# A change to a kernel

A Trainium2 kernel in raw Bass. Each change is traced through the code before it is run; then its result is given, and at the end why.

## The inputs

From the reference program:

~~~python
kernel_name = 'mk_gnn_resnorm_d2_gnn_r32_c5f608'
~~~

The reference program's inputs, by name, type and shape:

~~~text
x: float32 [10000, 512]
src: int32 [5000]
dst: int32 [5000]
edge_attr_512: float32 [5000, 512]
L0_gnn_W: float32 [512, 512]
L0_gnn_b: float32 [512]
L1_gnn_Wq: float32 [512, 512]
L1_gnn_bq: float32 [512]
L1_gnn_Wr: float32 [512, 1536]
L1_gnn_br: float32 [512]
L1_gnn_Wk: float32 [512, 512]
L1_gnn_bk: float32 [512]
L1_gnn_Wv: float32 [512, 512]
L1_gnn_bv: float32 [512]
L1_gnn_Wo: float32 [512, 512]
L1_gnn_bo: float32 [512]
L1_gnn_gamma: float32 [512]
L1_gnn_beta: float32 [512]
~~~

## The kernel

This version passes the check below. Parts that the changes do not touch are left out, as marked.

~~~python
from contextlib import ExitStack
import concourse.bass as bass
from concourse import mybir
F32 = mybir.dt.float32
F32R = mybir.dt.float32r
BF16 = mybir.dt.bfloat16
I32 = mybir.dt.int32
ALU = mybir.AluOpType
ACT = mybir.ActivationFunctionType
AX = mybir.AxisListType
P = 128
N = 10000
E = 5000
D = 512
H = 8
K = D // P
NT = -(-N // P)
# ... lines 18 to 20 left out
BE = 2 * P
NB = EP // BE
# ... lines 23 to 27 left out
WR_EDGE, W0, WR_SRC, WR_DST, WQ, WK, WV, WO = range(8)
# ... lines 29 to 32 left out
HOMES = 12
def wait(eng, sem, count):
    if isinstance(count, int) and count <= 0:
        return
    eng.wait_ge(sem, count)
# ... lines 38 to 49 left out
    for first, last in zip(bounds, bounds[1:]):
# ... lines 51 to 55 left out
def load_x1(nc, g, i):
    n = min(4, NT - 4 * i)
    to = g.x1_homes[i % HOMES][:, 0:n * D].rearrange("p (t d) -> p t d", t=n)
    nc.sync.dma_start(to, g.x1_table[4 * i * P:(4 * i + n) * P, :].rearrange("(t p) d -> p t d", p=P)).then_inc((g.node_in + g.x1_out)[i % HOMES], 16)
class Shared:
    pass
def gnn_kernel(nc, x, dst_in, src_in, eid_in, ea, weights, br, bv, rows, out):
# ... lines 63 to 74 left out
    g.x1_table = dram("x1_table", [NP, D], F32)
    g.coef_table = dram("coef_table", [NB, H, 2 * BE], F32)
    g.msg_table = dram("msg_table", [EP + P, D], F32)
    with ExitStack() as whole:
# ... lines 79 to 84 left out
        g.ps = banks(whole, "ps")
# ... lines 86 to 88 left out
        g.node_in = [sem(f"node_rows_in{s}") for s in range(8)]
# ... lines 90 to 125 left out
        g.over_hi = sb(whole, "rows_over_w_hi", [P, NW, K * D])
        g.over_lo = sb(whole, "rows_over_w_lo", [P, NW, K * D])
# ... lines 128 to 130 left out
        g.ones = sb(whole, "ones", [P, P])
        g.eps = sb(whole, "eps", [P, 1])
# ... lines 133 to 145 left out
        def w(half, slot, k, lo=0, n=D):
            return half[:, slot, k * D + lo:k * D + lo + n]
        def product(pe, to, left, right, first, last, onto=False):
# ... lines 149 to 151 left out
        g.acc_x = sb(whole, "acc_x", [P, D])
        g.acc_xx = sb(whole, "acc_xx", [P, D])
        g.sum_y = sb(whole, "sum_y", [P, D])
        g.sum_xx = sb(whole, "sum_xx", [P, D])
        g.sb, g.sem, g.banks, g.w, g.product = sb, sem, banks, w, product
        g.w_half, g.load_half = w_half, load_half
        with ExitStack() as front:
# ... lines 159 to 166 left out
            node = node_stage(nc, g)
# ... lines 168 to 200 left out
def prologue_stage(nc, g):
    sb, sem = g.sb, g.sem
    R = 4
# ... lines 204 to 206 left out
    with ExitStack() as ctx:
# ... lines 208 to 224 left out
        ps = g.ps
# ... lines 226 to 238 left out
        x_in = g.x_in = [sem(f"x_rows_and_dinv_in{s}") for s in range(R)]
# ... lines 240 to 261 left out
    def sync_program(sp):
# ... lines 263 to 276 left out
        for to, of in ((g.sdst, g.dst_in), (g.ssrc, g.src_in), (g.seid, g.eid_in)):
# ... lines 278 to 282 left out
        for i, (of, o) in enumerate(((g.sdst, 0), (g.ssrc, 0), (g.seid, 0), (g.sdst, 1))):
# ... lines 284 to 359 left out
    def scalar_program(act):
# ... lines 361 to 423 left out
        for j in range(NB + 1):
            one, two = first_and_second(j)
            next_one, next_two = first_and_second(j + 1)
            if j == NB:
                first, second, third, fourth = ahead(j)
# ... lines 429 to 453 left out
    def gpsimd_program(pool):
        def rows_of(table, to, t, i):
# ... lines 456 to 503 left out
    def tensor_program(pe):
# ... lines 505 to 509 left out
        def edge_part(t):
# ... lines 511 to 514 left out
            for k in range(K):
# ... lines 516 to 518 left out
                mm = g.product(pe, ps_r[t % 2][:], [h[:, t % R, k, :] for h in (ea_hi, ea_lo)],
# ... lines 520 to 542 left out
        for t in range(ET):
            mm = pe.matmul(ps_back[0][:, 0:NT], ix.hot_low[:, t, :], ix.hot_high[:, t, :], start=t == 0, stop=t == ET - 1)
# ... lines 545 to 562 left out
        for j in range(NB + 1):
            one, two = first_and_second(j)
            next_one, next_two = first_and_second(j + 1)
            if j == NB:
                first, second, third, fourth = ahead(j)
# ... lines 568 to 723 left out
def node_stage(nc, g):
    sb, sem = g.sb, g.sem
    with ExitStack() as ctx:
        RX = 8
        RS = 4
        RY = 4
# ... lines 730 to 735 left out
        x1 = sb(ctx, "node_x1", [P, RY, D])
        stats = sb(ctx, "node_stats", [P, RY, 6])
        mv = sb(ctx, "node_mv", [P, RY, 4])
        root = sb(ctx, "node_root", [P, RY, 1])
        ps = g.ps
        ps_t, ps_o = ps[0:2], ps[4:8]
# ... lines 742 to 751 left out
        x_in, rn_in = g.node_in, g.sum_in
# ... lines 753 to 761 left out
    def sync_program(sp):
        def load_later(i):
            g.load_half(sp, g.w_half(g.over_lo, i + EARLY), i + EARLY).then_inc(later_in, 16)
        def step(j, s, on):
            if isinstance(j, int) and j == 11:
                load_later(0)
            if s == 0 and not (isinstance(j, int) and (j < FIRST_PIECE or j + 8 >= AFTER_PIECES)):
                sp.wait_ge(later_in, (j - FIRST_PIECE) * 2 + 16)
                load_later((j - FIRST_PIECE) // 8 + 1)
            if on(0) and not (isinstance(j, int) and j < RX):
                wait(sp, y_ok, j - RX + 1)
                sp.dma_start(xr[:, s, :], g.x[bass.ds(j * P, P), :]).then_inc(x_in[s], 16)
            if on(10):
                q = (s - 10) % RY
                sp.wait_ge(x1_ok, j - 9)
                sp.dma_start(g.x1_table[bass.ds((j - 10) * P, P), :], x1[:, q, :]).then_inc(x1_out[q], 16)
        sweep(sp, NT, 10, 8, 16, step)
        sp.wait_ge(b_in, 64)
        for s in range(RY):
            sp.wait_ge(x1_out[s], 16 * ((NT - 1 - s) // RY + 1))
# ... lines 782 to 794 left out
        for acc in (g.acc_x, g.acc_xx, g.sum_y, g.sum_xx):
# ... lines 796 to 877 left out
    def tensor_program(pe):
# ... lines 879 to 883 left out
        def step(j, s, on):
            if on(5):
                q = (s - 5) % 2
                to = ps_o[(s - 5) % 4][:]
                pe.wait_ge(lo_ok, j - 4)
                pe.wait_ge(seed_ok, j - 4)
                for k in range(K):
                    mm = g.product(pe, to, [h[:, q, k, :] for h in (g_hi, g_lo)],
# ... lines 892 to 903 left out
    return sync_program, scalar_program, gpsimd_program, tensor_program, vector_program
def edge_stage(nc, g):
    sb, sem = g.sb, g.sem
    SN = 4
    with ExitStack() as ctx:
# ... lines 909 to 911 left out
        again = sb(ctx, "dst_rows_again", [P, 2, D])
        vt = sb(ctx, "v_turned", [P, 2, K, BE])
        both = sb(ctx, "dst_rows_and_msg", [P, 2, D])
        k_rows = sb(ctx, "k_rows", [P, 2, D])
        expo = sb(ctx, "expo", [H, 2, BE])
        total = sb(ctx, "total", [H, 2, BE + 1])
# ... lines 918 to 925 left out
        node = sb(ctx, "node_rows", [P, SN, D])
        bq_row = sb(ctx, "bq_row", [P, D])
        bk_row = g.bk_row
        ps = g.ps
        ps_r, ps_qk, ps_t, ps_o = ps[0:2], ps[2:4], ps[4:6], ps[6:8]
        def scores(b):
            bank = ps_t[1] if isinstance(b, int) and b == NB - 1 else ps_o[1]
            return bank[0:H, 0:BE]
        xt = [h[:, W0, :].rearrange("p (o k e) -> p o k e", o=2, k=K) for h in (g.w_hi, g.w_lo)]
# ... lines 935 to 948 left out
        q_mm, q_ok, k_mm, k_ok = sem("q_product"), sem("q_rows_ok"), sem("k_product"), sem("k_rows_ok")
        v_mm, v_ok = sem("v_product"), sem("v_ok")
        qk_ok, score_ok, a_t = sem("qk_multiplied"), sem("score_ok"), sem("score_turned")
        gap_ok, exp_ok, cp_ok = sem("gaps_ok"), sem("exp_ok"), sem("coef_ok")
        cp_out, coef_in = sem("coef_stored"), sem("coef_in")
        mul_ok, scan_ok, s_hi, s_lo = sem("v_weighted"), sem("v_summed"), sem("sum_high"), sem("sum_low")
        o_mm, u_ok, m_added, uu_ok, uu_added, xx_ok, xx_added = (sem(n) for n in (
            "o_product", "dst_rows_and_msg_ok", "msg_added", "sums_squared", "sum_squares_added", "dst_rows_squared", "dst_squares_added"))
# ... lines 957 to 963 stand in the diff
        mine = sem("edge_vector_step")
        MINE = 5
        coef_wide = sem("coef_wide")
        Z = NB - 1
        pick = part[0:H, 0, 0, :].rearrange("h (k p) -> h k p", k=K)
        wide = ps_t + ps_r
        late = [again, rows[:, :, 0, :], rows[:, :, 1, :]]
# ... lines 971 to 976 stand in the diff
            return LAST if isinstance(i, int) and i == NT - 1 else P
    def sync_program(sp):
        sp.dma_start(bq_row[:], g.rows[1:2, :].to_broadcast([P, D])).then_inc(const_in, 16)
        def step(j, s, on):
            if on(4):
                for q in range(2):
                    sp.wait_ge(u_ok, 2 * (j - 4) + q + 1)
                    sp.dma_start(g.msg_table[bass.ds((j - 4) * BE + q * P, P), :], both[:, q, :]).then_inc(u_out[q], 16)
# ... lines 985 to 990 left out
            if on(2):
# ... lines 992 to 996 left out
                for half in range(2):
                    of = c.rearrange("(k two) n -> two k n", two=2)[half:half + 1, :, :]
                    sp.dma_start(coef[half * 64:(half + 1) * 64, :, :, :].rearrange("p k c e -> p k (c e)"),
                                 of.to_broadcast([64, K, 2 * BE])).then_inc(coef_in, 16)
            if on(1):
                wait(sp, sq_added, SN * (j - 1))
                for q in range(SN):
                    i = (j - 1) * SN + q
                    if isinstance(i, int) and i >= NT:
                        continue
                    sp.dma_start(node[:, q, :], g.x1_table[bass.ds(i * P, P), :]).then_inc(node_in, 16)
        sweep(sp, NB, 4, 2, 6, step, tail=False)
        def store_u(b):
            for q in range(2):
                sp.wait_ge(u_ok, 2 * b + q + 1)
                sp.dma_start(g.msg_table[b * BE + q * P:b * BE + (q + 1) * P, :], late_u[max(b - Z + 2, 0)][:, q, :]).then_inc(u_out[q], 16)
        store_u(Z - 3)
        sp.wait_ge(r_mm, 2 * NB)
        for i in range(4):
            load_x1(nc, g, i)
        sp.wait_ge(scan_ok, K * (Z - 1))
# ... lines 1018 to 1034 stand in the diff
            sp.wait_ge(u_out[q], 16 * NB)
    def gpsimd_program(pool):
        def gather(j, s, q):
            t = 2 * j + q
            first = isinstance(j, int) and j < 2
            if not (isinstance(j, int) and j == 0):
                if q == 0 and not first:
                    pool.wait_ge(part_in[(s - 1) % 2], 2 * landed(j, s, 1, 2))
                pool.wait_ge(turned, 4 * (j - 1) + 3 + q)
            if not first:
                nc.gpsimd.tensor_copy(idx[:, q, :], g.edge_idx[:, bass.ds(t, 1), 0:3].rearrange("p t c -> p (t c)")).then_inc(idx_ok, 1)
                wait_alone(pool, idx_ok, t - 3, g.passed)
            for o in range(2):
                at = g.edge_idx[:, t, 1 + o:2 + o] if first else idx[:, q, 1 + o:2 + o]
                nc.gpsimd.indirect_dma_start(out=rows[:, q, o, :], out_offset=None, in_=g.x1_table,
                                             in_offset=bass.IndirectOffsetOnAxis(ap=at, axis=0)).then_inc(rows_in[q], 16)
        def gather_part(j, s, q):
            first = isinstance(j, int) and j < 2
            if q == 0 and not first:
                wait_alone(pool, r_turned, 2 * (j - 1), g.passed)
            at = g.edge_idx[:, 2 * j + q, 0:1] if first else idx[:, q, 0:1]
            nc.gpsimd.indirect_dma_start(out=part[:, s, q, :], out_offset=None, in_=g.edge_part,
                                         in_offset=bass.IndirectOffsetOnAxis(ap=at, axis=0)).then_inc(part_in[s], 16)
        for r, out in enumerate(g.x1_out):
# ... lines 1059 to 1063 left out
        nc.gpsimd.memset(total[:, :, 0:1], 0.0).then_inc(init_ok, 1)
        def weigh(b):
            for q in range(2):
                pool.wait_ge(k_ok, 2 * b + q + 1)
                nc.gpsimd.tensor_tensor(k_rows[:, q, :], k_rows[:, q, :], q_rows[:, q, :], ALU.mult).then_inc(qk_ok, 1)
        def step(j, s, on):
# ... lines 1070 to 1075 left out
            if on(2):
                weigh(j - 2)
                pool.wait_ge(node_in, 16 * nodes_up_to(j - 2))
                for q in range(SN):
                    i = (j - 2) * SN + q
                    wait(pool, x_added, i)
                    r = slice(0, n_nodes(i))
                    nc.gpsimd.tensor_tensor(g.acc_x[r, :], g.acc_x[r, :], node[r, q, :], ALU.add).then_inc(x_added, 1)
            if on(4):
                for q in range(2):
                    t = 2 * (j - 4) + q
                    pool.wait_ge(xx_ok, t + 1)
                    wait(pool, xx_added, t)
                    nc.gpsimd.tensor_tensor(g.sum_xx[:], g.sum_xx[:], again[:, q, :], ALU.add).then_inc(xx_added, 1)
            if on(3):
                for q in range(2):
                    t = 2 * (j - 3) + q
                    wait(pool, xx_added, t - 1)
                    nc.gpsimd.tensor_copy(idx2[:, q, :], g.edge_idx[:, bass.ds(t, 1), 2]).then_inc(again_idx, 1)
                    wait_alone(pool, again_idx, t + 1, g.passed)
                    nc.gpsimd.indirect_dma_start(out=again[:, q, :], out_offset=None, in_=g.x1_table,
                                                 in_offset=bass.IndirectOffsetOnAxis(ap=idx2[:, q, :], axis=0)).then_inc(again_in[q], 16)
        sweep(pool, NB, 4, 2, 6, step, tail=False)
        def add_nodes(b):
            pool.wait_ge(node_in, 16 * nodes_up_to(b))
            for i in range(SN * b, nodes_up_to(b)):
                pool.wait_ge(x_added, i)
                n = slice(0, n_nodes(i))
                nc.gpsimd.tensor_tensor(g.acc_x[n, :], g.acc_x[n, :], node[n, i - SN * b, :], ALU.add).then_inc(x_added, 1)
        def take_node_squares(b, dst_squares):
            for i in range(SN * b, nodes_up_to(b)):
                pool.wait_ge(sq_ok, i + 1)
                pool.wait_ge(sq_added, i)
# ... lines 1109 to 1124 stand in the diff
                if i == 0:
                    pool.wait_ge(xx_added, t - 1)
                elif i == 1:
                    pool.wait_ge(turned, 4 * NB)
                nc.gpsimd.indirect_dma_start(out=late[i][:, q, :], out_offset=None, in_=g.x1_table,
                                             in_offset=bass.IndirectOffsetOnAxis(ap=g.edge_idx[:, t, 2:3], axis=0)).then_inc(late_in[i][0][q], 16)
        pool.wait_ge(r_turned, 2 * (NB - 1))
        nc.gpsimd.affine_select(out=pick, in_=g.ones[0:H, :].unsqueeze(1).to_broadcast([H, K, P]), compare_op=ALU.is_ge, fill=0.0, base=0,
                                pattern=[[P, K], [1, P]], channel_multiplier=-(D // H)).then_inc(init_ok, 1)
        pool.wait_ge(init_ok, 4)
        nc.gpsimd.affine_select(out=pick, in_=pick, compare_op=ALU.is_ge, fill=0.0, base=D // H - 1,
# ... lines 1136 to 1144 stand in the diff
                act.wait_ge(r_mm, 2 * j) if o == 0 else act.wait_ge(q_mm, 2 * j)
            for q in range(2):
                act.wait_ge(turned, 4 * j + 2 * o + q + 1)
                nc.scalar.copy(xt[0][:, o, :, q * P:(q + 1) * P], ps_t[q][:].rearrange("p (k e) -> p k e", k=K)).then_inc(x_hi, 1)
        def r_high(b):
            for q in range(2):
                act.wait_ge(r_turned, 2 * b + q + 1)
                nc.scalar.copy(rt[0][:, :, q * P:(q + 1) * P], ps_r[q][:].rearrange("p (k e) -> p k e", k=K)).then_inc(r_hi, 1)
        def step(j, s, on):
            if on(4):
                for q in range(2):
                    t = 2 * (j - 4) + q
                    act.wait_ge(m_added, t + 1)
                    nc.scalar.activation(ps_o[q][:], both[:, q, :], ACT.Square).then_inc(uu_ok, 1)
                    nc.scalar.activation(again[:, q, :], again[:, q, :], ACT.Square).then_inc(xx_ok, 1)
            if on(3):
                act.wait_ge(scan_ok, K * (j - 3) + K)
                wait(act, o_mm, 2 * (j - 3))
                nc.scalar.copy(st[0], vt[:, (s - 3) % 2, :, :]).then_inc(s_hi, 1)
# ... lines 1164 to 1167 left out
            if on(2):
                act.wait_ge(gap_ok, j - 1)
                nc.scalar.activation(expo[:], expo[:], ACT.Exp, scale=float(D // H) ** -0.5).then_inc(exp_ok, 1)
                for q in range(SN):
                    i = (j - 2) * SN + q
                    act.wait_ge(x_added, i + 1)
                    r = slice(0, n_nodes(i))
                    nc.scalar.activation(node[r, q, :], node[r, q, :], ACT.Square).then_inc(sq_ok, 1)
            if on(0):
                high(j, 1)
            if on(1):
                act.wait_ge(v_mm, j)
                if isinstance(j, int) and j == 1:
                    act.wait_ge(bias_step, BIASES)
                wait(act, s_lo, j - 2)
# ... lines 1183 to 1193 stand in the diff
        def node_squares(b):
            for i in range(SN * b, nodes_up_to(b)):
                act.wait_ge(x_added, i + 1)
                n = slice(0, n_nodes(i))
                nc.scalar.activation(node[n, i - SN * b, :], node[n, i - SN * b, :], ACT.Square).then_inc(sq_ok, 1)
        def sum_high(b):
# ... lines 1200 to 1206 stand in the diff
        sum_high(Z - 2)
        exponents(Z)
        act.wait_ge(v_mm, NB)
# ... lines 1210 to 1223 stand in the diff
            for q in range(2):
                dve.wait_ge(x_hi, 4 * j + 2 * o + q + 1)
                v.tensor_tensor(xt[1][:, o, :, q * P:(q + 1) * P], ps_t[q][:].rearrange("p (k e) -> p k e", k=K),
                                xt[0][:, o, :, q * P:(q + 1) * P].bitcast(F32), ALU.subtract).then_inc(x_lo, 1)
        def maxima(b, s):
# ... lines 1229 to 1231 left out
            v.tensor_scalar(st0, goes_b[:, s, :], 1.0, -START, ALU.subtract, ALU.mult).then_inc(mine, 1)
# ... lines 1233 to 1239 left out
            v.tensor_tensor(expo[:, 0, :], expo[:, 0, :], m[:, 1:], ALU.subtract)
            v.tensor_tensor(expo[:, 1, :], scores(b), m[:, 1:], ALU.subtract).then_inc(gap_ok, 1)
        def coefficients(b, s):
            z = total[:, s, :]
# ... lines 1244 to 1246 left out
            v.tensor_copy(total[:, 1 - s, 0:1], z[:, BE:BE + 1])
# ... lines 1248 to 1251 left out
        def weigh_v(b, s):
            dve.wait_ge(coef_in, 32 * b + 32)
# ... lines 1254 to 1266 left out
        def sum_low(b, s):
            dve.wait_ge(s_hi, b + 1)
            v.tensor_tensor(st[1], vt[:, s, :, :], st[0].bitcast(F32), ALU.subtract).then_inc(s_lo, 1)
        def add_q(b, q):
            dve.wait_ge(q_mm, 2 * b + q + 1)
            wait(dve, qk_ok, 2 * (b - 1) + q + 1)
            v.tensor_tensor(q_rows[:, q, :], ps_qk[q][:], bq_row[:], ALU.add).then_inc(q_ok, 1)
        def add_k(b, q):
            dve.wait_ge(k_mm, 2 * b + q + 1)
            v.tensor_tensor(k_rows[:, q, :], ps_qk[q][:], bk_row[:], ALU.add).then_inc(k_ok, 1)
        def sum_scores(b, q):
            dve.wait_ge(qk_ok, 2 * b + q + 1)
            wait(dve, a_t, b)
            v.tensor_reduce(score[:, q, :], k_rows[:, q, :].rearrange("p (h d) -> p h d", h=H), AX.X, ALU.add).then_inc(score_ok, 1)
# ... lines 1281 to 1298 left out
        def step(j, s, on):
# ... lines 1300 to 1341 left out
            if on(2):
                for q in range(SN):
# ... lines 1344 to 1348 left out
                    rows_of = slice(0, n_nodes(i))
                    v.tensor_tensor(g.acc_xx[rows_of, :], g.acc_xx[rows_of, :], node[rows_of, q, :], ALU.add).then_inc(sq_added, 1)
        sweep(dve, NB, 4, 2, 6, step, tail=False)
        def add_rows(b, q, o, rows_of, rows_sem, rows_count, to):
            t = 2 * b + q
            dve.wait_ge(o_mm, t + 1)
            dve.wait_ge(rows_sem[q], rows_count)
            if to is k_rows:
                dve.wait_ge(score_ok, 2 * NB)
            else:
                dve.wait_ge(u_out[q], 16 * b)
                dve.wait_ge(uu_ok, t - 1)
            v.scalar_tensor_tensor(to[:, q, :], o[q][:], g.is_last[:, t:t + 1], rows_of[:, q, :], ALU.mult, ALU.add).then_inc(u_ok, 1)
# ... lines 1362 to 1365 left out
        def add_sum_squares(b, q, o):
            t = 2 * b + q
            dve.wait_ge(uu_added, t)
            dve.wait_ge(uu_ok, t + 1)
            v.tensor_tensor(g.acc_xx[:], g.acc_xx[:], o[q][:], ALU.add).then_inc(uu_added, 1)
        def late_rows(i, q):
            add_rows(Z - 2 + i, q, late_o[i], late[i], late_in[i][0], late_in[i][1], late_u[i])
            add_messages(Z - 2 + i, q, late_o[i])
        for q in range(2):
            add_k(Z - 1, q)
        for q in range(2):
            add_rows(Z - 3, q, ps_o, again, again_in, 16 * (Z - 2), both)
            add_messages(Z - 3, q, ps_o)
        for q in range(2):
            sum_scores(Z - 1, q)
        dve.wait_ge(sq_added, SN * (Z - 1))
        for q in range(2):
            add_sum_squares(Z - 3, q, ps_o)
# ... lines 1384 to 1397 left out
        for q in range(2):
            dve.wait_ge(k_ok, 2 * Z + q + 1)
            v.tensor_tensor(k_rows[:, q, :], k_rows[:, q, :], q_rows[:, q, :], ALU.mult).then_inc(qk_ok, 1)
# ... lines 1401 to 1409 left out
        late_rows(0, 0)
        sum_low(Z - 1, (Z - 1) % 2)
        late_rows(0, 1)
        for q in range(2):
            add_sum_squares(Z - 2, q, late_o[0])
        def last_low(m):
            dve.wait_ge(s_hi, Z + m + 1)
            v.tensor_tensor(rt[1][:, m, :], vt[:, Z % 2, m, :], rt[0][:, m, :].bitcast(F32), ALU.subtract).then_inc(s_lo, 1)
        dve.wait_ge(v_ok, K * NB)
        dve.wait_ge(mul_ok, 2 * Z)
        for m in range(K):
            to = vt[:, Z % 2, m, :]
            dve.wait_ge(coef_wide, m + 1)
            v.tensor_tensor(to, to, wide[m][:, BE:], ALU.mult).then_inc(mul_ok, 1)
            dve.wait_ge(mul_ok, 2 * Z + m + 1)
            v.tensor_tensor_scan(to, wide[m][:, 0:BE], to, carry[:, m:m + 1], ALU.mult, ALU.add).then_inc(scan_ok, 1)
# ... lines 1426 to 1440 stand in the diff
                i = 4 * j + 2 * o + q
                pe.wait_ge(rows_in[q], 32 * j + 32)
                wait(pe, x_lo, i - 1)
# ... lines 1444 to 1446 left out
        def by_columns(slots, parts, ms):
            n = len(slots) * K
            for m in ms:
                for i in range(n):
                    slot, k = slots[i // K], i % K
                    mm = g.product(pe, two(ps_r)[m // 2][:, m % 2, :], [g.w(h, slot, k, m * P, P) for h in (g.w_hi, g.w_lo)],
                                   parts(i // K, k), i == 0, i == n - 1)
            return mm
        def by_rows(to, left, slot):
            for k in range(K):
                mm = g.product(pe, to, left(k), [g.w(h, slot, k) for h in (g.w_hi, g.w_lo)], k == 0, k == K - 1)
            return mm
        def sources(b, q):
            for i in range(2 * K):
                o, k = i // K, i % K
                mm = g.product(pe, ps_r[q][:], [h[:, o, k, q * P:(q + 1) * P] for h in xt],
                               [g.w(h, (WR_SRC, WR_DST)[o], k) for h in (g.w_hi, g.w_lo)], i == 0, i == 2 * K - 1)
            mm.then_inc(r_mm, 1)
# ... lines 1465 to 1470 left out
        def turn_scores(b):
            pe.wait_ge(score_ok, 2 * b + 2)
            if not (isinstance(b, int) and b == Z):
                wait(pe, uu_added, 2 * b - 2)
# ... lines 1475 to 1477 left out
        def messages(b, q):
            wait(pe, uu_added, 2 * (b - 1) + q + 1)
# ... lines 1480 to 1483 left out
            by_rows(ps_o[q][:], lambda k: [h[:, k, q * P:(q + 1) * P] for h in st], WO).then_inc(o_mm, 1)
        def keys(b, q):
            pe.wait_ge(q_ok, 2 * b + q + 1)
            by_rows(ps_qk[q][:], lambda k: [h[:, k, q * P:(q + 1) * P] for h in rt], WK).then_inc(k_mm, 1)
        def queries(b, q):
            wait(pe, k_ok, 2 * (b - 1) + q + 1)
            by_rows(ps_qk[q][:], lambda k: [h[:, 1, k, q * P:(q + 1) * P] for h in xt], WQ).then_inc(q_mm, 1)
        def left_r(o, k):
            return [h[:, k, :] for h in rt]
        def step(j, s, on):
            if isinstance(j, int) and j == 0:
                pe.wait_ge(bias_step, BIAS_SPLIT)
                by_rows(ps_qk[0][:], lambda k: [h[:, k, 0:P] for h in rt], WK).then_inc(bias_step, 1)
                for m in range(K):
                    for k in range(K):
                        mm = g.product(pe, two(ps_r)[m // 2][:, m % 2, 0:P], [g.w(h, WV, k, m * P, P) for h in (g.w_hi, g.w_lo)],
# ... lines 1500 to 1523 left out
            if on(1):
                pe.wait_ge(r_lo, 2 * j)
                by_columns([WV], left_r, range(K)).then_inc(v_mm, 1)
                for q in range(2):
                    keys(j - 1, q)
        sweep(pe, NB, 3, 2, 6, step, tail=False)
# ... lines 1530 to 1542 left out
        by_columns([WV], left_r, range(2, K)).then_inc(v_mm, 1)
# ... lines 1544 to 1553 left out
        for q in range(2):
            by_rows(late_o[1][q][:], lambda k: [h[:, k, q * P:(q + 1) * P] for h in st], WO).then_inc(o_mm, 1)
        pe.wait_ge(uu_added, 2 * (Z - 1))
        for k in range(K):
            pe.wait_ge(s_lo, Z + k + 1)
            for q in range(2):
                mm = g.product(pe, late_o[2][q][:], [h[:, k, q * P:(q + 1) * P] for h in rt], [g.w(h, WO, k) for h in (g.w_hi, g.w_lo)], k == 0, k == K - 1)
                if k == K - 1:
                    mm.then_inc(o_mm, 1)
    return sync_program, scalar_program, gpsimd_program, tensor_program, vector_program
def finish_stage(nc, g):
    sb, sem = g.sb, g.sem
# ... lines 1566 to 1572 stand in the diff
    with ExitStack() as ctx:
        more = sb(ctx, "fin_x1_more", [P, HOMES - 8, K * D])
        consts = sb(ctx, "fin_consts", [P, 3, K])
        mean = sb(ctx, "fin_mean", [P, K])
# ... lines 1577 to 1579 left out
        lo = sb(ctx, "fin_factor_lo", [P, 2, K])
        lo_turned = sb(ctx, "fin_shift_lo_turned", [P, K])
        mirror = sb(ctx, "fin_mirror", [P, P])
# ... lines 1583 to 1590 left out
        root = sb(ctx, "fin_root", [P, RM, 1])
# ... lines 1592 to 1594 left out
        ps = g.ps
        g.x1_homes = g.x1_homes + [more[:, i, :] for i in range(HOMES - 8)]
        scale = ps[1]
        sum_banks = ps[3:8] + [ps[0], ps[2]]
        def quarter(slot, j):
            return slot[:, j % 4 * D:(j % 4 + 1) * D]
        def x1(j):
            return quarter(g.x1_homes[j // 4 % HOMES], j)
        def u(j):
            return quarter((g.over_lo[:, WK, :], g.over_lo[:, WV, :], u_more)[j // 4 % 3], j)
        def y(j):
            return quarter((g.over_lo, g.over_hi)[j // 4 % 2][:, WO, :], j)
# ... lines 1607 to 1615 left out
        sums_ok = g.sums_ok
        u_ok, tot_ok, var_ok, std_ok, mirrored = (sem(n) for n in (
            "fin_x_copied", "fin_totals", "fin_var_ok", "fin_std", "fin_mirrored"))
        split_ok, rows_ok, wide_ok, shift_ok = (sem(n) for n in (
            "fin_factors_split", "fin_rows_spread", "fin_scale_spread", "fin_shift_ok"))
        u_in = g.sum_in + g.x_in[2:4] + g.part_in + g.x_in[0:2] + g.again_in
        x_in = g.node_in + g.x1_out
        x_before = [landed(NT - 1 - s, 0, 0, 8) for s in range(8)] + [landed(NT - 1 - s, 0, 0, 4) for s in range(4)]
        u_before = [landed(NT - 1 - s, 0, 0, 4) for s in range(4)] + [32 * ET // 4] * 2 + [32 * NB // 2] * 2 + [32 * ET // 4 + 16] * 2 + [16 * (NB - 2)] * 2
        us_ok, pool_ok, sum_ok, stat_ok, root_ok, scale_ok, norm_ok = (sem(n) for n in (
            "fin_u_scaled_in_psum", "fin_u_scaled_by_pool", "fin_y_summed", "fin_stat", "fin_root_ok", "fin_scale_ok", "fin_norm"))
        open_ok = g.open_ok
        BANKS = 4 + len(sum_banks)
        SCALE_IN_PSUM, SCALE_ROW = 1, 2
# ... lines 1630 to 1648 stand in the diff
            if j % 8 == 0 and 4 * i < NT:
                sp.wait_ge(sum_ok, 4 * (i - HOMES) + 4)
                load_x1(nc, g, i)
            r = LAST if j == NT - 1 else P
            sp.wait_ge(norm_ok, j + 1)
            sp.dma_start(g.out[j * P:j * P + r, :], y(j)[0:r, :]).then_inc(y_out[j % RY], 16)
        sp.wait_ge(const_in, 128)
        for s in range(RY):
            sp.wait_ge(y_out[s], y_before[s] + 16 * ((NT - 1 - s) // RY + 1))
    def gpsimd_program(pool):
        pool.wait_ge(g.coef_scanned, K * (NB - 1))
        nc.gpsimd.affine_select(out=mirror[:], in_=g.ones[:], compare_op=ALU.is_equal, fill=0.0, base=1 - P, pattern=[[1, P]], channel_multiplier=1).then_inc(mirrored, 1)
        for out in g.u_out:
            pool.wait_ge(out, 16 * NB)
        for k in range(NT + LATE):
            if k < NT:
                pool.wait_ge(u_ok, k + 1)
                nc.gpsimd.indirect_dma_start(out=u(k), out_offset=None, in_=g.msg_table,
                                             in_offset=bass.IndirectOffsetOnAxis(ap=g.last_edge[:, k:k + 1], axis=0),
                                             bounds_check=EP - 1, oob_is_err=False).then_inc(u_in[k % R], 16)
            j = k - LATE
            if j >= 0 and by_pool(j):
                pool.wait_ge(wide_ok, SCALE_ROW)
                pool.wait_ge(u_in[j % R], u_before[j % R] + 16 * (j // R + 1))
                nc.gpsimd.tensor_tensor(u(j), u(j), scale_row[:], ALU.mult).then_inc(pool_ok, 1)
# ... lines 1674 to 1695 stand in the diff
        pe.wait_ge(shift_ok, K)
        for j in range(NT):
            if by_pool(j):
                wait(pe, norm_ok, j - 6)
                pe.wait_ge(u_ok, j + 1)
                pe.matmul(bank(j), ones_r[:], shift[:].rearrange("p k n -> p (k n)"), start=True, stop=False)
                pe.matmul(bank(j), g.ident[:], x1(j), start=False, stop=False)
                pe.wait_ge(pool_ok, scaled_by_pool(j))
                pe.matmul(bank(j), g.ident[:], u(j), start=False, stop=True).then_inc(sum_ok, 1)
            else:
                pe.wait_ge(u_ok, j + 1)
                pe.wait_ge(us_ok, scaled_in_psum(j))
# ... lines 1708 to 1724 stand in the diff
        act.wait_ge(split_ok, 4)
        for k in range(K):
# ... lines 1727 to 1735 stand in the diff
                act.wait_ge(stat_ok, 2 * j + 2)
                n = j % 2 + 1
                nc.scalar.activation(root[:, m:m + n, :], mv[:, m:m + n, 1:2], ACT.Sqrt, bias=g.eps[:]).then_inc(root_ok, 1)
            j = k - NORM
# ... lines 1740 to 1743 left out
    def vector_program(dve):
        v = nc.vector
        steps = g.steps
        def then(ins):
# ... lines 1748 to 1756 stand in the diff
        then(v.tensor_scalar(mean[:], ps[0][:, 0:K], 1.0 / N, None, ALU.mult))
        then(v.tensor_tensor(var[:], mean[:], mean[:], ALU.mult))
        then(v.scalar_tensor_tensor(var[:], ps[0][:, K:2 * K], 1.0 / N, var[:], ALU.mult, ALU.subtract))
        v.tensor_scalar(var[:], var[:], 0.0, None, ALU.max).then_inc(var_ok, 1)
        then(v.tensor_tensor(mean[:], mean[:], consts[:, 0, :], ALU.add))
        then(v.tensor_tensor(mean[:], consts[:, 0, :], mean[:], ALU.subtract))
# ... lines 1763 to 1765 left out
        v.tensor_copy(hi[:, 0, :], factor[:, 0, :]).then_inc(split_ok, 1)
        dve.wait_ge(split_ok, 1)
        v.tensor_tensor(lo[:, 0, :], factor[:, 0, :], hi[:, 0, :].bitcast(F32), ALU.subtract).then_inc(split_ok, 1)
        v.tensor_tensor(scale_hi[:], g.ident[:].unsqueeze(1).to_broadcast([P, K, P]),
                        hi[:, 0, :].bitcast(F32).unsqueeze(2).to_broadcast([P, K, P]), ALU.mult).then_inc(split_ok, 1)
        then(v.tensor_tensor(mean[:], mean[:], factor[:, 0, :], ALU.mult))
        then(v.tensor_tensor(factor[:, 1, :], mean[:], consts[:, 2, :], ALU.add))
        v.tensor_copy(hi[:, 1, :], factor[:, 1, :]).then_inc(split_ok, 1)
        dve.wait_ge(split_ok, 4)
        v.tensor_tensor(lo[:, 1, :], factor[:, 1, :], hi[:, 1, :].bitcast(F32), ALU.subtract).then_inc(split_ok, 1)
        dve.wait_ge(mirrored, 2)
        v.tensor_copy(lo_turned[:], ps[2][:, 0:K]).then_inc(split_ok, 1)
        dve.wait_ge(split_ok, 6)
        for k in range(K):
            dve.wait_ge(rows_ok, K + k + 1)
            v.scalar_tensor_tensor(shift[:, k, :], mirror[:], lo_turned[:, k:k + 1], shift_hi[:, k, :], ALU.mult, ALU.add).then_inc(shift_ok, 1)
        dve.wait_ge(wide_ok, SCALE_ROW)
        dve.wait_ge(open_ok, BANKS)
        for k in range(NT + PAIRED + 1):
            j = k
            if j < NT and not by_pool(j):
                dve.wait_ge(u_in[j % R], u_before[j % R] + 16 * (j // R + 1))
                wait(dve, norm_ok, j - 6)
                v.tensor_tensor(bank(j), u(j), scale[:], ALU.mult).then_inc(us_ok, 1)
# ... lines 1790 to 1792 left out
            if pair:
                dve.wait_ge(root_ok, done // 2 + 1)
                v.reciprocal(rstd[:, m:m + n, :], root[:, m:m + n, :]).then_inc(scale_ok, 1)
            j = k - STATS
            if 0 <= j < NT:
                dve.wait_ge(sum_ok, j + 1)
# ... lines 1799 to 1806 left out
    return sync_program, scalar_program, gpsimd_program, tensor_program, vector_program
_OUTS = [((N, D), "float32")]
def kernel(**inputs):
# ... lines 1810 to 1813 left out
    def padded(rows, n, fill=0):
        to = np.full((n,) + rows.shape[1:], fill, rows.dtype)
        to[:rows.shape[0]] = rows
        return to
# ... lines 1818 to 1837 left out
~~~

## The check

Each version is built for the chip and then run in the instruction-level simulator with its race detector on. The run must end, and the outputs must be finite and agree with the reference within bounds. A version can fail by a data race, a semaphore race, a deadlock, NaN or inf, wrong values, a read of memory that it has not written, or a refusal by the build. The simulator fills memory that was never written with NaN and refuses most reads of bytes that still belong to an earlier tile. The race detector takes semaphore waits and drains, with what follows from them, as order. Queue order serves between TensorE's matmuls and transposes, except in the row-tile case below; on another engine it does not order a compute instruction's write after an earlier compute instruction's read, whatever the distance. It also counts as data races, when nothing orders them, two engines on one PSUM bank and 32-partition quadrant, reads included; two matmuls from different row tiles of one tiling mode into one bank and quadrant; and two Pool instructions in which different Q7 cores both read or both write the same 16 partitions, the cores being counted from each operand's start partition. A wait on an engine's compute instruction covers its earlier compute instructions. Most reads of SBUF or PSUM bytes last written under another tensor's name are refused, padding included.

## Change 1, to the kernel above

~~~diff
--- before.py
+++ after.py
@@ -957,7 +957,7 @@
         u_out = [sem(f"dst_rows_and_msg_out{s}") for s in range(2)]
         g.u_out = u_out
         g.v_mm, g.k_mm, g.o_mm, g.coef_scanned, g.s_lo = v_mm, k_mm, o_mm, scan_ok, s_lo
-        g.uu_ok, g.uu_added, g.xx_added = uu_ok, uu_added, xx_added
+        g.uu_ok, g.uu_added, g.xx_added, g.u_ok = uu_ok, uu_added, xx_added, u_ok
         sums_ok = g.sums_ok = sem("fin_sums")
         node_in = sem("node_in")
         sq_ok, sq_added, x_added = sem("square_ok"), sem("square_added"), sem("node_added")
@@ -971,6 +971,8 @@
         late_in = [(again_in, 16 * NB - 32), (rows_in, 32 * NB + 16), (g.x_in, 32 * ET // 4 + 16)]
         late_u = [both, both, k_rows]
         late_o = [ps_o, ps_qk, ps_o]
+        late_sq = g.over_lo[:, W0, :].rearrange("p (t d) -> p t d", t=4)
+        g.last_u, g.last_square = k_rows, g.over_hi[:, W0, 0:D]
         def nodes_up_to(b):
             return min(SN * (b + 1), NT) if isinstance(b, int) else SN * (b + 1)
         def n_nodes(i):
@@ -1018,17 +1020,24 @@
         sp.wait_ge(cp_ok, Z)
         c = g.coef_table[Z - 1, :, :]
         sp.dma_start(c, expo[:].rearrange("h c e -> h (c e)")).then_inc(cp_out, 16)
+        sp.wait_ge(sq_added, SN * Z)
+        for q in range(NT - SN * Z):
+            sp.dma_start(node[:, q, :], g.x1_table[(SN * Z + q) * P:(SN * Z + q + 1) * P, :]).then_inc(node_in, 16)
         sp.wait_ge(cp_out, 16 * Z)
         for half in range(2):
             of = c.rearrange("(k two) n -> two k n", two=2)[half:half + 1, :, :]
             sp.dma_start(coef[half * 64:(half + 1) * 64, :, :, :].rearrange("p k c e -> p k (c e)"), of.to_broadcast([64, K, 2 * BE])).then_inc(coef_in, 16)
+        sp.wait_ge(coef_in, 32 * Z)
         sp.wait_ge(q_mm, 2 * NB)
         for i in range(4, 6):
             load_x1(nc, g, i)
-        sp.wait_ge(sq_added, SN * Z)
-        for q in range(NT - SN * Z):
-            sp.dma_start(node[:, q, :], g.x1_table[(SN * Z + q) * P:(SN * Z + q + 1) * P, :]).then_inc(node_in, 16)
-        for b in range(Z - 2, NB):
+        store_u(Z - 2)
+        sp.wait_ge(k_mm, 2 * NB)
+        sp.wait_ge(v_mm, NB)
+        for i in range(6, 8):
+            load_x1(nc, g, i)
+        g.load_consts(sp)
+        for b in range(Z - 1, NB):
             store_u(b)
         sp.wait_ge(const_in, 80)
         for q in range(2):
@@ -1109,16 +1118,15 @@
                 pool.wait_ge(xx_added, dst_squares)
                 n = slice(0, n_nodes(i))
                 nc.gpsimd.tensor_tensor(g.sum_xx[n, :], g.sum_xx[n, :], node[n, i - SN * b, :], ALU.subtract).then_inc(sq_added, 1)
-        def add_dst_squares(b, rows_of, nodes):
-            for q in range(2):
-                t = 2 * b + q
-                pool.wait_ge(xx_ok, t + 1)
-                pool.wait_ge(xx_added, t)
-                pool.wait_ge(sq_added, nodes)
-                nc.gpsimd.tensor_tensor(g.sum_xx[:], g.sum_xx[:], rows_of[:, q, :], ALU.add).then_inc(xx_added, 1)
+        def add_dst_squares(t, rows_of, nodes):
+            pool.wait_ge(xx_ok, t + 1)
+            pool.wait_ge(xx_added, t)
+            pool.wait_ge(sq_added, nodes)
+            nc.gpsimd.tensor_tensor(g.sum_xx[:], g.sum_xx[:], rows_of, ALU.add).then_inc(xx_added, 1)
         weigh(Z - 1)
         add_nodes(Z - 1)
-        add_dst_squares(Z - 3, again, SN * (Z - 1))
+        for q in range(2):
+            add_dst_squares(2 * (Z - 3) + q, again[:, q, :], SN * (Z - 1))
         for i in range(3):
             for q in range(2):
                 t = 2 * (Z - 2 + i) + q
@@ -1136,9 +1144,15 @@
                                 pattern=[[-P, K], [-1, P]], channel_multiplier=D // H).then_inc(init_ok, 1)
         take_node_squares(Z - 1, 2 * (Z - 2))
         add_nodes(Z)
+        for q in range(2):
+            pool.wait_ge(late_in[2][0][q], late_in[2][1])
+            pool.wait_ge(x_added, NT + q)
+            nc.gpsimd.tensor_tensor(g.acc_x[:], g.acc_x[:], late[2][:, q, :], ALU.subtract).then_inc(x_added, 1)
         take_node_squares(Z, 2 * (Z - 2))
-        for i in range(3):
-            add_dst_squares(Z - 2 + i, late[i], NT)
+        for i in range(4):
+            add_dst_squares(2 * (Z - 2) + i, late_sq[:, i, :], NT)
+        for q in range(2):
+            add_dst_squares(2 * Z + q, again[:, q, :], NT)
     def scalar_program(act):
         def high(j, o):
             if not (isinstance(j, int) and j == 0):
@@ -1183,11 +1197,14 @@
                 for m in range(K):
                     nc.scalar.activation(vt[:, (s - 1) % 2, m, :], two(ps_r)[m // 2][:, m % 2, :], ACT.Identity, bias=g.bv_col[:, m:m + 1]).then_inc(v_ok, 1)
         sweep(act, NB, 4, 2, 6, step, tail=False)
-        def squares(b, u, rows_of, to):
-            for q in range(2):
-                act.wait_ge(m_added, 2 * b + q + 1)
-                nc.scalar.activation(to[q][:], u[:, q, :], ACT.Square).then_inc(uu_ok, 1)
-                nc.scalar.activation(rows_of[:, q, :], rows_of[:, q, :], ACT.Square).then_inc(xx_ok, 1)
+        def sum_square(b, q, u, to):
+            act.wait_ge(m_added, 2 * b + q + 1)
+            nc.scalar.activation(to[q][:], u[:, q, :], ACT.Square).then_inc(uu_ok, 1)
+        def row_square(b, q, rows_of):
+            nc.scalar.activation(rows_of[:, q, :], rows_of[:, q, :], ACT.Square).then_inc(xx_ok, 1)
+        def late_row_square(i, q):
+            act.wait_ge(late_in[i][0][q], late_in[i][1])
+            nc.scalar.activation(late_sq[:, 2 * i - 2 + q, :], late[i][:, q, :], ACT.Square).then_inc(xx_ok, 1)
         def exponents(b):
             act.wait_ge(gap_ok, b + 1)
             nc.scalar.activation(expo[:], expo[:], ACT.Exp, scale=float(D // H) ** -0.5).then_inc(exp_ok, 1)
@@ -1200,7 +1217,9 @@
             act.wait_ge(scan_ok, K * b + K)
             act.wait_ge(o_mm, 2 * b)
             nc.scalar.copy(st[0], vt[:, b % 2, :, :]).then_inc(s_hi, 1)
-        squares(Z - 3, both, again, ps_o)
+        for q in range(2):
+            sum_square(Z - 3, q, both, ps_o)
+            row_square(Z - 3, q, again)
         exponents(Z - 1)
         node_squares(Z - 1)
         r_high(Z)
@@ -1210,14 +1229,27 @@
         act.wait_ge(s_lo, Z - 1)
         for m in range(K):
             nc.scalar.activation(vt[:, Z % 2, m, :], two(ps_r)[m // 2][:, m % 2, :], ACT.Identity, bias=g.bv_col[:, m:m + 1]).then_inc(v_ok, 1)
+        node_squares(Z)
+        act.wait_ge(q_mm, 2 * NB)
+        for i in (1, 2):
+            for q in range(2):
+                late_row_square(i, q)
         sum_high(Z - 1)
-        squares(Z - 2, late_u[0], late[0], late_o[0])
-        node_squares(Z)
+        act.wait_ge(k_mm, 2 * NB)
+        for q in range(2):
+            sum_square(Z - 2, q, late_u[0], late_o[0])
+            row_square(Z - 2, q, late[0])
+            g.copy_ahead(act, q)
         for m in range(K):
             act.wait_ge(scan_ok, K * Z + m + 1)
             nc.scalar.copy(rt[0][:, m, :], vt[:, Z % 2, m, :]).then_inc(s_hi, 1)
-        squares(Z - 1, late_u[1], late[1], late_o[1])
-        squares(Z, late_u[2], late[2], late_o[2])
+            g.copy_ahead(act, 2 + m)
+        for q in range(2):
+            sum_square(Z - 1, q, late_u[1], late_o[1])
+        act.wait_ge(u_ok, 2 * Z + 1)
+        nc.scalar.activation(late_o[2][0][:], late_u[2][:, 0, :], ACT.Square).then_inc(uu_ok, 1)
+        act.wait_ge(u_ok, 2 * Z + 2)
+        nc.scalar.activation(g.last_square, late_u[2][:, 1, :], ACT.Square).then_inc(uu_ok, 1)
     def vector_program(dve):
         v = nc.vector
         def low(j, o):
@@ -1426,15 +1458,21 @@
             if m >= 1:
                 last_low(m - 1)
         last_low(K - 1)
-        for i in (1, 2):
-            for q in range(2):
-                late_rows(i, q)
-        dve.wait_ge(x_added, NT)
-        dve.wait_ge(m_added, 2 * NB)
+        for q in range(2):
+            late_rows(1, q)
+        dve.wait_ge(x_added, NT + 2)
+        dve.wait_ge(m_added, 2 * Z)
         v.tensor_tensor(g.sum_y[:], g.sum_y[:], g.acc_x[:], ALU.add).then_inc(sums_ok, 1)
-        for i in (1, 2):
-            for q in range(2):
-                add_sum_squares(Z - 2 + i, q, late_o[i])
+        dve.wait_ge(uu_added, 2 * (Z - 1))
+        dve.wait_ge(sq_added, NT)
+        dve.wait_ge(xx_added, 2 * NB)
+        v.tensor_tensor(g.acc_xx[:], g.acc_xx[:], g.sum_xx[:], ALU.subtract).then_inc(sums_ok, 1)
+        for q in range(2):
+            add_rows(Z, q, late_o[2], late[2], late_in[2][0], late_in[2][1], late_u[2])
+        dve.wait_ge(sums_ok, 2)
+        for q in range(2):
+            add_sum_squares(Z - 1, q, late_o[1])
+        add_sum_squares(Z, 0, late_o[2])
     def tensor_program(pe):
         def turn(j, o):
             for q in range(2):
@@ -1566,7 +1604,7 @@
     R = 12
     RY = 8
     RM = 8
-    AHEAD = 10
+    AHEAD, AHEAD_EARLY = 10, 6
     PAIR, NORM = 12, 15
     STATS, PAIRED = 2, 4
     LATE = 4
@@ -1630,19 +1668,24 @@
         y_out = g.w_in[1:5] + g.row_out[0:2] + g.u_out
         y_before = [32] * 3 + [16] + [16 * ET // 4] * 2 + [16 * NB] * 2
         mine = g.step_v
-    def sync_program(sp):
+    def load_consts(sp):
         sp.wait_ge(g.coef_scanned, K * (NB - 1))
         for i in range(3):
             sp.dma_start(consts[:, i, :], g.rows[3 + i:4 + i, :].rearrange("a (k p) -> p (a k)", p=P), allow_slow_non_contiguous=True).then_inc(const_in, 16)
-        sp.wait_ge(g.k_mm, 2 * NB)
-        sp.wait_ge(g.v_mm, NB)
-        for i in range(6, 8):
-            load_x1(nc, g, i)
+    def copy_ahead(act, j):
+        i = j // 4
+        act.wait_ge(x_in[i % HOMES], x_before[i % HOMES] + 16 * (i // HOMES + 1))
+        wait(act, sum_ok, j - R + 1)
+        nc.scalar.copy(u(j), x1(j)).then_inc(u_ok, 1)
+    g.load_consts, g.copy_ahead = load_consts, copy_ahead
+    def sync_program(sp):
         sp.wait_ge(g.o_mm, 2 * NB)
         sp.wait_ge(g.uu_ok, 2 * NB)
-        sp.wait_ge(g.uu_added, 2 * NB)
+        sp.wait_ge(g.uu_added, 2 * NB - 1)
         sp.wait_ge(g.xx_added, 2 * NB)
         for i in range(8, HOMES):
+            if i == HOMES - 1:
+                sp.wait_ge(tot_ok, 1)
             load_x1(nc, g, i)
         for j in range(NT):
             i = HOMES + j // 8
@@ -1674,22 +1717,29 @@
     def tensor_program(pe):
         def write_whole(to):
             pe.matmul(to[:], g.w(g.w_hi, WO, 0, 0, P), g.w(g.w_hi, WO, 0), start=True, stop=True).then_inc(open_ok, 1)
+        def total(i, of, first=False):
+            for k in range(K):
+                mm = pe.matmul(ps[0][:, i * K + k:i * K + k + 1], of[:, k * P:(k + 1) * P], g.ones[:, 0:1],
+                               start=first and k == 0, stop=True, skip_group_check=True)
+            return mm
         pe.wait_ge(g.coef_scanned, K * NB)
-        for i, acc in enumerate((g.sum_y, g.acc_xx)):
-            pe.wait_ge(sums_ok, i + 1)
-            for k in range(K):
-                mm = pe.matmul(ps[0][:, i * K + k:i * K + k + 1], acc[:, k * P:(k + 1) * P], g.ones[:, 0:1], start=True, stop=True)
-        mm.then_inc(tot_ok, 1)
-        pe.wait_ge(g.uu_added, 2 * NB)
+        pe.wait_ge(sums_ok, 1)
+        total(0, g.sum_y, True)
+        for q in range(2):
+            pe.wait_ge(g.u_ok, 2 * NB - 1 + q)
+            total(0, g.last_u[:, q, :])
+        pe.wait_ge(g.uu_ok, 2 * NB)
+        total(1, g.last_square)
+        pe.wait_ge(g.uu_added, 2 * NB - 1)
+        total(1, g.acc_xx).then_inc(tot_ok, 1)
         for whole in sum_banks[0:5]:
             write_whole(whole)
-        pe.wait_ge(split_ok, 3)
+        pe.wait_ge(mirrored, 1)
+        pe.wait_ge(split_ok, 5)
+        pe.matmul(ps[2][:, 0:K], mirror[:], lo[:, 1, :], start=True, stop=True).then_inc(mirrored, 1)
         pe.wait_ge(rows_ok, K)
         pe.matmul(scale[:], ones_r[:], scale_hi[:].rearrange("p k n -> p (k n)"), start=True, stop=False)
         pe.matmul(scale[:], ones_r[:], scale_lo[:].rearrange("p k n -> p (k n)"), start=False, stop=True).then_inc(wide_ok, 1)
-        pe.wait_ge(mirrored, 1)
-        pe.wait_ge(split_ok, 5)
-        pe.matmul(ps[2][:, 0:K], mirror[:], lo[:, 1, :], start=True, stop=True).then_inc(mirrored, 1)
         pe.wait_ge(split_ok, 6)
         for whole in sum_banks[5:7]:
             write_whole(whole)
@@ -1708,17 +1758,10 @@
                 pe.matmul(bank(j), ones_r[:], shift[:].rearrange("p k n -> p (k n)"), start=False, stop=False, skip_group_check=True)
                 pe.matmul(bank(j), g.ident[:], x1(j), start=False, stop=True, skip_group_check=True).then_inc(sum_ok, 1)
     def scalar_program(act):
-        def copy(j):
-            i = j // 4
-            act.wait_ge(x_in[i % HOMES], x_before[i % HOMES] + 16 * (i // HOMES + 1))
-            wait(act, sum_ok, j - R + 1)
-            nc.scalar.copy(u(j), x1(j)).then_inc(u_ok, 1)
-        act.wait_ge(g.k_mm, 2 * NB)
-        act.wait_ge(g.v_mm, NB)
-        for j in range(AHEAD):
-            copy(j)
+        nc.scalar.activation(root[:, 0, :], g.eps[:], ACT.Sqrt)
         act.wait_ge(var_ok, 1)
         nc.scalar.activation(var[:], var[:], ACT.Sqrt, bias=g.eps[:]).then_inc(std_ok, 1)
+        copy_ahead(act, AHEAD_EARLY)
         act.wait_ge(split_ok, 2)
         for k in range(K):
             nc.scalar.activation(scale_lo[:, k, :], g.ident[:], ACT.Copy, scale=lo[:, 0, k:k + 1]).then_inc(rows_ok, 1)
@@ -1727,9 +1770,11 @@
             nc.scalar.activation(shift_hi[:, k, :], g.ident[:], ACT.Copy, scale=hi[:, 1, k:k + 1].bitcast(F32)).then_inc(rows_ok, 1)
         act.wait_ge(wide_ok, SCALE_IN_PSUM)
         nc.scalar.copy(scale_row[:], scale[:]).then_inc(wide_ok, 1)
+        for j in range(AHEAD_EARLY + 1, AHEAD):
+            copy_ahead(act, j)
         for k in range(AHEAD, NT + NORM):
             if k < NT:
-                copy(k)
+                copy_ahead(act, k)
             j = k - PAIR
             if 0 <= j < NT and (j % 2 == 1 or j == NT - 1):
                 m = j // 2 * 2 % RM
@@ -1748,9 +1793,7 @@
             steps[0] += 1
             ins.then_inc(mine, 1)
             dve.wait_ge(mine, steps[0])
-        dve.wait_ge(g.uu_added, 2 * NB)
         dve.wait_ge(g.xx_added, 2 * NB)
-        v.tensor_tensor(g.acc_xx[:], g.acc_xx[:], g.sum_xx[:], ALU.subtract).then_inc(sums_ok, 1)
         v.tensor_copy(ones_r[:], g.ones[:])
         dve.wait_ge(const_in, 128)
         dve.wait_ge(tot_ok, 1)
~~~

### Trace

1. The hunks in order.
 - Edge setup: `u_ok` is exported. `late_sq` is `over_lo` slot W0, four quarters. `last_u` is `k_rows`, `last_square` is `over_hi` W0.
 - Edge sync: node loads move before the last coef broadcast, a `coef_in` wait is added, `store_u(Z-2)` and the loads of homes 6 and 7 move up, and `load_consts` is called here.
 - Pool: `add_dst_squares` works per tile, and two subtractions of `late[2]` from `acc_x` are added.
 - ACT: squares of `late[1]`, `late[2]` go to `late_sq`, `copy_ahead(0..5)` is interleaved, and the last squares go to `ps_o[0]` and `last_square`.
 - DVE: batch Z loses its message additions and one square addition, and the `sum_xx` subtraction moves in.
 - Finish: home 11 waits for `tot_ok`, totals accumulate in `ps[0]`, the mirror matmul moves up, ACT gains a dummy Sqrt, and its copies are respread.

2. Constants. NT = 79. The printed slices fit NB = 20, Z = 19, ET = 40, so SN*Z = 76 and three node tiles remain.

3. Edge sync, deadlock? The broadcast `coef_in` of batch 18 now sits behind `sp.wait_ge(sq_added, SN * Z)`, 76. That count needs Pool's `take_node_squares(Z-1)`, which follows gathers waiting `turned, 4*NB`. Could DVE be stuck in `weigh_v(18)` before turning batch 19? Sync has already passed `sp.wait_ge(r_mm, 2 * NB)`, so all turning is finished. ACT's `node_squares(Z-1)` follows `exponents(Z-1)`, already met by `cp_ok, Z`. No cycle. `coef_in, 32*Z` counts batches 0..18 exactly.

4. `store_u(Z-2)` waits `u_ok` 35 and 36 from `late_rows(0, q)`. Those need `u_out` 16*17, given by `store_u(Z-3)`, and nothing later from sync. `late_rows(1, q)` then needs `u_out` 16*18, supplied by this store. Closed.

5. `load_consts` before `wait_ge(const_in, 80)`: can the wait be met by the three new increments? The final count 128 is 80 + 48, so five DMAs came before, `bq_row` among them. DVE read `bq_row` in `add_q` long before `scan_ok` 76, which sync waits for. The DVE wait on `const_in` is left out, but `bq_row`'s arrival can be known only at the full 80. The five are then ordered before the new loads, so the later wait is already met.

6. Does `consts` land on live edge bytes? The allocation lines are partly left out. The old path ran it after all `u_out` waits; the new one has `coef_scanned` 76, `k_mm`, `v_mm`, and also `u_ok` 36 through `store_u(Z-2)`. `late_rows(0, ·)` follows the batch 19 weighting on DVE. The `coef_wide` loop after it contains no call of `coefficients`, so `total`'s last use on DVE is most likely among lines 1401 to 1409, before `u_ok` 36. `coef` was read by scan 76. `k_rows` is still live, and the new `tot_ok` wait on home 11 places it beneath `more`, not beneath `consts`. No printed line shows a conflict; exact addresses stay unseen.

7. Pool. `add_nodes(Z)` brings `x_added` to 79; the subtractions wait 79 and 80, and give 81 = NT + 2, which DVE awaits. `late[2]` is now squared out of place, so nobody alters it. Each q waits its gather.

8. `xx_ok` numbering. After Z-3 it is 34. ACT issues `late_row_square` (1,0), (1,1), (2,0), (2,1): 35 to 38, slots 2i-2+q = 0 to 3. `row_square(Z-2)` gives 39 and 40. Pool waits t+1 for t = 34..37 with `late_sq[:, i]`, then t = 38, 39 with `again`. Each count matches its buffer.

9. `late_sq` lies over `xt[1]`. ACT waits `q_mm, 2*NB`; PE's earlier `sources` are covered too, as MATMULs complete in order by the Trainium skill's page "TensorE: Matmul & The Clock Gate". Writes and reads both use the name `over_lo`. Whether a home uses W0 is left out: homes 0 to 3 are released by `r_mm`, 4 and 5 by `q_mm`, so WQ fits them but W0 would too. This remains a risk, unproved. `last_square` is written and read as `over_hi`.

10. ACT deadlock? `node_squares(Z)` needs the node loads (step 3) and Pool `add_nodes(Z)`, which waits on nothing later from ACT. `late_in` gathers are issued earlier on Pool. `copy_ahead(0..3)` writes `over_lo` WK after `k_mm, 2*NB`; `copy_ahead(4), (5)` writes WV after `act.wait_ge(v_mm, NB)`. Homes 0 and 1 were loaded after `r_mm`. `sum_ok` waits are nonpositive and skipped.

11. `uu_ok`: 34, then 36 (Z-2), 38 (Z-1), 39 and 40. The square into `ps_o[0]` waits `u_ok` 39, so `add_rows(Z,0)` has read that bank; DVE and PE may then use `ps_o[1]`, another bank. `add_sum_squares(Z,0)` waits `uu_ok` 39 and raises `uu_added` to 39 = 2*NB-1.

12. Arithmetic. `m_added` stops at 38 = 2*Z, and all its waits fit. Batch 19 contributes u - x: minus x in `acc_x`, plus u through `total(0, last_u)`. The squares are `acc_xx` with tile 38's addition, plus `last_square` for tile 39, less `sum_xx`. DVE waits `sq_added` 79, `xx_added` 40 and `uu_added` 36 before subtracting, then `sums_ok` 2 before adding more. Nothing is counted twice.

13. `ps[0]`. Only the first matmul has `start=True`. By the skill's PSUM page it clears the bits over the whole bank and written quadrants, here all four. Columns 1 to 7 therefore overwrite first and accumulate afterwards. Had each total restarted, earlier sums could have been overwritten; none does. `coef_scanned, K*NB` frees the bank from DVE scans. `skip_group_check=True` is already used with `start=False` elsewhere.

14. `write_whole` on banks 3 to 7 now follows `uu_added` 39. Bank 7 was last read by `add_rows(Z,1)`, covered by `u_ok` 40; bank 6 by the 39th addition; banks 2 and 3 by the 37th and 38th. No bank conflict.

15. The mirror matmul earlier: `split_ok` 5 comes from DVE without `wide_ok`, and `mirrored` 1 from Pool. `scale` still waits `rows_ok, K`, and `split_ok` 3 is covered by 5. ACT's `copy_ahead(6)` needs only home 1. No cycle.

16. Pool reaches `mirror` sooner, since `xx_ok` 40 is earlier, but that count follows `late_rows(0, ·)` and `coef_scanned` 76 remains. The dummy Sqrt writes `root[:, 0]` after ACT passed `u_ok` 40, which follows `xx_added` 40 and `sq_added` 79, so Pool is done with `node`. Its later rewrite is ordered through `std_ok`, DVE and `stat_ok`.

17. Loads over `more`: homes 8 to 10 follow `o_mm` and `uu_ok` 40, `xx_added` 40 and the `u_out` waits, covering DVE, ACT, Pool and the stores. `k_rows` has PE as an extra late reader, and home 11 waits `tot_ok`.

18. Weighing: no count, bank or sum fails in the printed lines. Residual risks are hidden placements: W0 against homes 4 and 5, and `consts` against edge tensors. The riskiest new access is PE's late read of `last_u` against the refill of home 11, closed by `sp.wait_ge(tot_ok, 1)`. The forecast is a pass.

Verdict before the run: it passes the check (chance of passing: 75 in 100).

### Result

The version passed the check. It also gave the right result on a Trainium2 chip.

## Why change 1 passed

A near version failed with a data race:

~~~text
RaceCondition: Single-core race (core 0)
WRITE(fin_x1_more) without proper synchronization with prior op READ(k_rows) which is PE instruction #6068, but this WRITE is only synchronized with PE instructions through #6063. The current op is SDMA packets on HWDGE queue of SP (qSPDynamicHW) engines 0,1,2,3,4,5,6,7,8,9,10,11,12,13,14,15 (#521 on engine 0).
Prior Instruction I-8683 :  PE Matmult wait:S[dst_rows_and_msg_ok]>=39 out=[dt.float32@ps0_set:[[512, 128], [1, 1]]] in=[dt.float32@ones_set:[[128, 128], [1, 1]], dt.float32@k_rows_set:[[1024, 128], [1, 128]]] start_tensor_calc=False stop_tensor_calc=True tile_size=(128, 128) tile_position=(0, 0) 
[cut]
~~~

From that version to this one:

~~~diff
--- before.py
+++ after.py
@@ -1685,4 +1685,6 @@
         sp.wait_ge(g.xx_added, 2 * NB)
         for i in range(8, HOMES):
+            if i == HOMES - 1:
+                sp.wait_ge(tot_ok, 1)
             load_x1(nc, g, i)
         for j in range(NT):
@@ -1821,5 +1823,5 @@
             dve.wait_ge(rows_ok, K + k + 1)
             v.scalar_tensor_tensor(shift[:, k, :], mirror[:], lo_turned[:, k:k + 1], shift_hi[:, k, :], ALU.mult, ALU.add).then_inc(shift_ok, 1)
-        dve.wait_ge(wide_ok, SCALE_IN_PSUM)
+        dve.wait_ge(wide_ok, SCALE_ROW)
         dve.wait_ge(open_ok, BANKS)
         for k in range(NT + PAIRED + 1):
~~~

The riskiest part is that batch Z's message rows are no longer added on DVE. PE sums them straight from `k_rows` through `total(0, g.last_u[:, q, :])`, which makes PE a late reader of bytes that a finish-stage load reuses.

The near version shows the fault. A `fin_x1_more` write was unordered with PE #6068, which waits `dst_rows_and_msg_ok` for 39 and reads `k_rows`. That is the first `last_u` matmul. The load had waited `o_mm` 40, `uu_ok` 40, `uu_added` 39 and `xx_added` 40. None of these follows the PE totals. Ordering reached PE #6063, and K = 4 matmuls of `total(0, g.sum_y, True)` fit between, so #6063 is likely the last `o_mm` product.

Now `if i == HOMES - 1: sp.wait_ge(tot_ok, 1)` holds home 11 until the last total. A wait on a compute instruction covers its engine's earlier compute instructions, by the check's text. Homes 8 to 10 are not held, and the passing run shows that they needed no such wait.

The other differing line, `dve.wait_ge(wide_ok, SCALE_ROW)`, keeps DVE off the `scale` bank while ACT copies it. The message does not concern it, and the kernel before the change has it.

The sums hold because only the first matmul into `ps[0]` has `start=True`. By the PSUM page, a second start there would clear the bits of the open sums.

The trace in hindsight. The forecast was right. Steps 17 and 18 decided it: PE is the extra late reader of `k_rows`, and `tot_ok` holds home 11. The near run confirms that pair. The recounts agree: `x_added` 81, `xx_ok` 35 to 40, `uu_added` 39, `m_added` 38, `const_in` 80 + 48 = 128. Steps 6, 9 and 16 rested on placements that are not printed: `consts` against edge tensors, W0 against homes 4 and 5, and `root` against `node`. Step 5 leaned on a left-out wait for `bq_row`. The pass settles these doubts for the simulator's check. The chip run shows a right result only, not the absence of a race.

To carry over. When a change moves the last read of a buffer to another engine, check every load that reuses those bytes for a wait on that engine's new reads; the old waits on the former readers may not cover them.
